# A change to a kernel

A Trainium2 kernel in raw Bass for eight cores. Each change is traced through the code before it is run; then its result is given, and at the end why.

## The inputs

From the reference program:

~~~python
kernel_name = 'mk_seq_preln_d1_jaxref_2048_2ab35a'
def setup_inputs(seed: int = 0):
    np.random.seed(seed)
    _w = jnp.asarray
    def _L0_attn_setup():
        import jax, jax.numpy as jnp
        import numpy as np
        D_MODEL = 2048
        N_QUERY = 4
        N_HEAD = 8
        D_HEAD = D_MODEL // (N_QUERY * N_HEAD)
        D_KV = D_HEAD * N_HEAD
        BATCH, SEQ = (2, 2048)
        key = jax.random.key(seed)
        ks = jax.random.split(key, 5)
        w_scale = 1.0 / np.sqrt(D_MODEL).astype(np.float32)
        x = jax.random.normal(ks[0], (BATCH, SEQ, D_MODEL), jnp.float32)
        Wq = jax.random.normal(ks[1], (D_MODEL, D_MODEL), jnp.float32) * w_scale
        Wk = jax.random.normal(ks[2], (D_KV, D_MODEL), jnp.float32) * w_scale
        Wv = jax.random.normal(ks[3], (D_KV, D_MODEL), jnp.float32) * w_scale
        memory = jax.random.normal(ks[4], (D_KV, D_KV), jnp.float32) * 0.02
        memory_norm = jnp.ones((D_KV, 1), jnp.float32)
        memory_weight = jnp.ones((1,), jnp.float32)
        return dict(x=x, Wq=Wq, Wk=Wk, Wv=Wv, memory=memory, memory_norm=memory_norm, memory_weight=memory_weight)
    _L0_attn_in = _L0_attn_setup()
    def _L0_ffn_setup():
        import jax, jax.numpy as jnp
        import numpy as np
        HIDDEN = 2048
        INTER = 8192
        B, S = (4, 1024)
        def _qmatmul(x, w_int8, scale):
            y = jnp.einsum('bsh,ho->bso', x, w_int8.astype(x.dtype))
            return y * scale
        key = jax.random.key(seed)
        ks = jax.random.split(key, 7)
        x = jax.random.normal(ks[0], (B, S, HIDDEN), dtype=jnp.float32)
        w_gate = jax.random.randint(ks[1], (HIDDEN, INTER), -128, 128, dtype=jnp.int32).astype(jnp.int8)
        w_up = jax.random.randint(ks[2], (HIDDEN, INTER), -128, 128, dtype=jnp.int32).astype(jnp.int8)
        w_down = jax.random.randint(ks[3], (INTER, HIDDEN), -128, 128, dtype=jnp.int32).astype(jnp.int8)
        s_gate = jax.random.uniform(ks[4], (INTER,), dtype=jnp.float32) * 0.02 + 0.001
        s_up = jax.random.uniform(ks[5], (INTER,), dtype=jnp.float32) * 0.02 + 0.001
        s_down = jax.random.uniform(ks[6], (HIDDEN,), dtype=jnp.float32) * 0.02 + 0.001
        return {'x': x, 'w_gate': w_gate, 'w_up': w_up, 'w_down': w_down, 's_gate': s_gate, 's_up': s_up, 's_down': s_down}
    _L0_ffn_in = _L0_ffn_setup()
    _d = {
        "L0_attn_x": _L0_attn_in["x"],
        "L0_attn_Wq": _L0_attn_in["Wq"],
        "L0_attn_Wk": _L0_attn_in["Wk"],
        "L0_attn_Wv": _L0_attn_in["Wv"],
        "L0_attn_memory": _L0_attn_in["memory"],
        "L0_attn_memory_norm": _L0_attn_in["memory_norm"],
        "L0_attn_memory_weight": _L0_attn_in["memory_weight"],
        "L0_ffn_w_gate": _L0_ffn_in["w_gate"],
        "L0_ffn_w_up": _L0_ffn_in["w_up"],
        "L0_ffn_w_down": _L0_ffn_in["w_down"],
        "L0_ffn_s_gate": _L0_ffn_in["s_gate"],
        "L0_ffn_s_up": _L0_ffn_in["s_up"],
        "L0_ffn_s_down": _L0_ffn_in["s_down"],
    }
    _x0 = _d["L0_attn_x"]
    _d["L0_attn_x"] = jax.random.normal(jax.random.fold_in(jax.random.key(seed), 1), (4, 2048, 2048), dtype=_x0.dtype)
    del _x0
    return _d
~~~

## The kernel

This version passes the check below.

~~~python
import contextlib
import numpy as np
import ml_dtypes
import concourse.bass as bass
import concourse.mybir as mybir
from concourse.bass_utils import run_bass_kernel_spmd
F32 = mybir.dt.float32
BF16 = mybir.dt.bfloat16
I8 = mybir.dt.int8
I32 = mybir.dt.int32
AF = mybir.ActivationFunctionType
ALU = mybir.AluOpType
AX = mybir.AxisListType
BF = ml_dtypes.bfloat16
D = 2048
INTER = 8192
EPS = 1e-5
RD = 1.0 / 2048.0
HALF_EXP = 0x1FBD1DF5
BOUND = -1.05 / 8.0
SEM_NAMES = (
    "const", "wv", "wk", "memw", "xs0", "xs1", "xs2", "x1a", "x1b", "out",
    "ring0", "ring1", "ring2", "ring3",
    "bn", "sqrt", "apply", "tr", "trev", "kv", "kvfree", "ksq", "qsq", "vinit", "wcol", "csu",
    "fdone", "ffree", "bias", "sc", "ex", "av", "avfree", "num", "rcp", "pt", "padd", "stat",
    "emin", "eexp", "sigma", "tm", "var2", "sqrt2", "ln2", "th", "fuse", "y", "dve", "pool", "accz",
)
MEM_AT = {6: (0, 0), 9: (0, 1), 12: (0, 2), 15: (0, 3), 22: (1, 0), 25: (1, 1), 28: (1, 2), 31: (1, 3)}
ELU_AT = {p - 1: m for p, m in MEM_AT.items()}
STAT_AT = {7: (0, 0), 10: (0, 1), 13: (0, 2), 16: (0, 3), 23: (1, 0), 26: (1, 1), 29: (1, 2)}
LS_AT = 17
LN2_AT = (18, 19, 20)
V_LS = 24
V_LN = 28
def group_size(key):
    return {"q": 16, "g": 16, "u": 16, "d": 16, "md": 4, "mf": 4}.get(key[0], 1)
def pair_groups(P):
    b, i2 = divmod(P, 16)
    j = i2 + 2
    m = MEM_AT.get(P)
    md = [("md",) + m] if m else []
    mf = [("mf",) + m + (fc,) for fc in range(4)] if m else []
    if b == 0 and j < 16:
        return ([("qn", j - 1, 1)] + md + [("q", j, 0)] + mf[0:2] + [("q", j, 1)] + mf[2:4] + [("qn", j, 0)])
    if P == 14:
        return [("qn", 15, 1)]
    if P == LS_AT:
        return [("ls", 0, 0), ("ls", 0, 1)]
    return md + mf
def ffn_groups(b):
    out = []
    for qt in range(4):
        for it in range(16):
            out += [("g", b, qt, it), ("u", b, qt, it)]
        out += [("d", b, qt, dch) for dch in range(16)]
    return out
PRO_KN = [("kn", m) for m in range(10)]
POST = [("q", 0, 0), ("kn", 10), ("q", 0, 1), ("kn", 11), ("kn", 12), ("qn", 0, 0), ("q", 1, 0), ("kn", 13),
        ("kn", 14), ("kn", 15), ("q", 1, 1), ("qn", 0, 1), ("qn", 1, 0)]
PAIRS = [pair_groups(P) for P in range(32)]
FFN = [ffn_groups(0), ffn_groups(1)]
FFN_ORDER = FFN[0][:V_LS] + [("ls", 1, 0), ("ls", 1, 1)] + FFN[0][V_LS:] + FFN[1]
ORDER = PRO_KN + POST + [g for p in PAIRS for g in p] + FFN_ORDER
GI = {g: i for i, g in enumerate(ORDER)}
FV = {g: v for v, g in enumerate(FFN[0] + FFN[1])}
QI = {(j, b): 2 * j + b for j in range(16) for b in range(2)}
MI = {m: i for i, m in enumerate(MEM_AT.values())}
def steps_of(groups):
    parts = [(g, c) for g in groups for c in range(group_size(g))]
    n = len(parts)
    return [parts[k * n // 16:(k + 1) * n // 16] for k in range(16)]
FILL = [steps_of(p) for p in PAIRS]
DONE = [[g for g, c in FILL[P][k] if c == group_size(g) - 1] for P in range(32) for k in range(16)]
def av_step(kt):
    return {11: 14, 12: 15, 13: 15, 14: 16, 15: 17}.get(kt, kt + 4)
AV_AT = {}
for _P in range(32):
    for _kt in range(16):
        AV_AT.setdefault(16 * _P + av_step(_kt), []).append((_P, _kt))
KV = []
for _i in range(16):
    KV.append(("v", _i))
    if _i % 4 == 3:
        KV += [("k", _i // 4, kc) for kc in range(4)]
KVI = {g: i for i, g in enumerate(KV)}
def unit_of(key):
    return key[1] if key[0] == "q" else 16 + FV[key]
def slot_of(unit):
    return (unit + 2) % 4
def freed_by(unit):
    return ("q", unit, 1) if unit < 16 else (FFN[0] + FFN[1])[unit - 16]
def build_nc():
    nc = bass.Bass("TRN2", target_bir_lowering=False)
    x_d = nc.dram_tensor("x", [2048, D], F32, kind="ExternalInput").ap()
    xt_d = nc.dram_tensor("xt", [16, 128, 1024], F32, kind="ExternalInput").ap()
    wqt_d = nc.dram_tensor("wqt", [16, 128, 2048], F32, kind="ExternalInput").ap()
    wkt_d = nc.dram_tensor("wkt", [4, 128, 2048], F32, kind="ExternalInput").ap()
    wvt_d = nc.dram_tensor("wvt", [128, 8192], F32, kind="ExternalInput").ap()
    mem_d = nc.dram_tensor("memi", [128, 2048], F32, kind="ExternalInput").ap()
    mnorm_d = nc.dram_tensor("mnorm", [128, 512], F32, kind="ExternalInput").ap()
    mw_d = nc.dram_tensor("mw", [128, 1], F32, kind="ExternalInput").ap()
    wf_d = nc.dram_tensor("wf8", [192, 128, 2048], I8, kind="ExternalInput").ap()
    sg_d = nc.dram_tensor("sg", [128, 64], F32, kind="ExternalInput").ap()
    su_d = nc.dram_tensor("su", [128, 64], F32, kind="ExternalInput").ap()
    sd_d = nc.dram_tensor("sd", [128, 16], F32, kind="ExternalInput").ap()
    eyeb_d = nc.dram_tensor("eyeb", [128, 128], BF16, kind="ExternalInput").ap()
    blk_d = nc.dram_tensor("blk", [128, 128], BF16, kind="ExternalInput").ap()
    ones_d = nc.dram_tensor("ones", [128, 128], F32, kind="ExternalInput").ap()
    yt_d = nc.dram_tensor("yt", [16, 128, 1024], F32, kind="ExternalOutput").ap()
    with contextlib.ExitStack() as es:
        def sbt(n, shp, dt):
            return es.enter_context(nc.sbuf_tensor(n, shp, dt))
        def pst(n):
            return es.enter_context(nc.psum_tensor(n, [128, 512], F32))
        eyeb = sbt("eyeb_s", [128, 128], BF16)
        blk = sbt("blk_s", [128, 128], BF16)
        ones = sbt("ones_s", [128, 128], F32)
        mem_s = sbt("mem_s", [128, 4, 512], BF16)
        mnorm = sbt("mnorm_s", [128, 4, 128], BF16)
        mw_s = sbt("mw_s", [128, 1], F32)
        wcol = sbt("wcol", [128, 2], F32)
        epsc = sbt("epsc", [128, 1], F32)
        sg_s = sbt("sg_s", [128, 64], F32)
        su_s = sbt("su_s", [128, 64], F32)
        sd_s = sbt("sd_s", [128, 16], F32)
        bias_s = sbt("bias_s", [128, 64], F32)
        kmq = sbt("kmq", [128, 16], F32)
        kmax = sbt("kmax", [128, 4], F32)
        qm = sbt("qm", [128, 1], F32)
        bnd = sbt("bnd", [128, 1], F32)
        bst = sbt("bst", [128, 2, 24], F32)
        stat = sbt("stat", [128, 2, 8], F32)
        k_fm = sbt("k_fm", [128, 4, 2048], BF16)
        v_tm = sbt("v_tm", [128, 16, 4, 192], BF16)
        q0 = sbt("q0", [128, 16, 512], BF16)
        q1 = sbt("q1", [128, 16, 512], BF16)
        x1a = sbt("x1a", [128, 16, 512], F32)
        x1b = sbt("x1b", [128, 16, 512], F32)
        fused = sbt("fused", [128, 16, 512], BF16)
        ring = sbt("ring", [128, 4, 2048], BF16)
        et = sbt("et", [128, 10, 512], BF16)
        sigma = sbt("sigma", [128, 4, 512], BF16)
        sqb = sbt("sqb", [128, 2, 512], BF16)
        num = sbt("num", [128, 512], BF16)
        den = sbt("den", [128, 512], F32)
        rm = sbt("rm", [128, 512], F32)
        tm = sbt("tm", [128, 2, 512], F32)
        pt = sbt("pt", [128, 512], F32)
        acc = sbt("acc", [128, 2, 512], F32)
        sbank = [pst("ps%d" % i) for i in range(4)]
        avb = [pst("pav0"), pst("pav1")]
        fbank = [pst("pf0"), pst("pf1")]
        tbank = [avb[h][:].bitcast(BF16) for h in range(2)]
        S = {k: es.enter_context(nc.semaphore("s_" + k)) for k in SEM_NAMES}
        qs = [q0, q1]
        x1s = [x1a, x1b]
        lnown = x1b[:].bitcast(BF16).rearrange("p a (h t) -> p (a h) t", h=2)
        lnoth = x1a[:].bitcast(BF16).rearrange("p a (h t) -> p (a h) t", h=2)
        lnq = [lnown[:, 0:16, :], lnown[:, 16:32, :], lnoth[:, 0:16, :], lnoth[:, 16:32, :]]
        wv = q1
        wk = fused[:].rearrange("p a t -> p (a t)").rearrange("p (j f) -> p j f", f=2048)
        ring_flat = ring[:].rearrange("p s f -> p (s f)").bitcast(F32)
        xstage = [ring_flat[:, 0:2048], ring_flat[:, 2048:4096],
                  q0[:].rearrange("p a t -> p (a t)").bitcast(F32)[:, 2048:4096]]
        ringw = [ring[:, s, :].rearrange("p (c m) -> p c m", m=128) for s in range(4)]
        lnst = [et[:, 4 * s:4 * s + 4, :].rearrange("p a t -> p (a t)") for s in range(2)]
        th = et[:, 8:10, :].rearrange("p a t -> p (a t)").bitcast(F32)
        ga = sqb[:, 0, :]
        sig32 = sigma[:].rearrange("p a t -> p (a t)").bitcast(F32)
        nmean = sig32[:, 0:512]
        rstd = sig32[:, 512:1024]
        v_ev = v_tm[:].rearrange("p i a (c d) -> p i a c d", d=64)
        def run_pe(t):
            def transposes(i):
                t.wait_ge(S["apply"], i + 1)
                for h in range(2):
                    if i > 0:
                        t.wait_ge(S["trev"], 2 * i - 1 + h)
                    for c in range(8):
                        cc = 8 * h + c
                        ins = t.transpose(tbank[h][:, c * 128:(c + 1) * 128],
                                          lnst[i % 2][:, cc * 128:(cc + 1) * 128], eyeb[:])
                    ins.then_inc(S["tr"], 1)
            def project_v(i):
                gi = KVI["v", i]
                if i == 0:
                    t.wait_ge(S["wv"], 16)
                t.wait_ge(S["trev"], 2 * i + 2)
                if gi >= 4:
                    t.wait_ge(S["kvfree"], gi - 3)
                for c in range(16):
                    ins = t.matmul(sbank[gi % 4][:], lnq[i // 4][:, c, (i % 4) * 128:(i % 4 + 1) * 128],
                                   wv[:, c, :], start=(c == 0), stop=(c == 15))
                ins.then_inc(S["kv"], 1)
            def project_k(qt, kc):
                gi = KVI["k", qt, kc]
                if qt == 0 and kc == 0:
                    t.wait_ge(S["wk"], 64)
                t.wait_ge(S["kvfree"], gi - 3)
                for c in range(16):
                    ins = t.matmul(sbank[gi % 4][:], wk[:, kc, c * 128:(c + 1) * 128], lnq[qt][:, c, :],
                                   start=(c == 0), stop=(c == 15))
                ins.then_inc(S["kv"], 1)
            def part(key, c):
                kind = key[0]
                gi = GI[key]
                bank = fbank[gi % 2][:]
                n = group_size(key)
                if c == 0 and gi >= 2:
                    t.wait_ge(S["ffree"], gi - 1)
                if kind in ("q", "g", "u", "d"):
                    unit = unit_of(key)
                    if c == 0:
                        t.wait_ge(S["ring%d" % slot_of(unit)], 16 * (unit // 4 + 1))
                    w = ringw[slot_of(unit)][:, c, :]
                    if kind == "q":
                        rhs = lnq[key[2]][:, c, :]
                    elif kind in ("g", "u"):
                        if c == 0 and key[2:] == (0, 0) and kind == "g":
                            t.wait_ge(S["ln2"], 16 * (key[1] + 1))
                        rhs = qs[key[1]][:, c, :]
                    else:
                        if key[3] == 0:
                            t.wait_ge(S["fuse"], 64 * key[1] + 16 * key[2] + c + 1)
                        rhs = fused[:, c, :]
                elif kind == "kn":
                    t.wait_ge(S["ksq"], key[1] + 1)
                    w, rhs = blk[:], sigma[:, key[1] % 4, :]
                elif kind == "qn":
                    t.wait_ge(S["qsq"], QI[key[1:]] + 1)
                    w, rhs = blk[:], sqb[:, key[2], :]
                elif kind == "md":
                    if c == 0:
                        t.wait_ge(S["sigma"], 4 * MI[key[1:3]] + 4)
                    w, rhs = mnorm[:, c, :], sigma[:, c, :]
                elif kind == "mf":
                    w, rhs = mem_s[:, c, key[3] * 128:(key[3] + 1) * 128], sigma[:, c, :]
                else:
                    t.wait_ge(S["stat"], 16 * (key[1] + 1))
                    w, rhs = ones[:], acc[:, key[2], :]
                ins = t.matmul(bank, w, rhs, start=(c == 0), stop=(c == n - 1))
                if c == n - 1:
                    ins.then_inc(S["fdone"], 1)
            def group(key):
                for c in range(group_size(key)):
                    part(key, c)
            def scores(P, k):
                n = 16 * P + k
                kc = P % 4
                q = qs[P // 16]
                if k == 0:
                    t.wait_ge(S["ffree"], GI["q", P % 16, P // 16] + 1)
                if n == 0:
                    t.wait_ge(S["kvfree"], 32)
                if n >= 2:
                    t.wait_ge(S["ex"], 2 * (n - 1))
                t.matmul(sbank[2 * (n % 2)][:], k_fm[0:64, kc, k * 128:(k + 1) * 128], q[0:64, P % 16, :],
                         start=True, stop=True, tile_position=(0, 0))
                t.matmul(sbank[2 * (n % 2) + 1][:], k_fm[64:128, kc, k * 128:(k + 1) * 128], q[64:128, P % 16, :],
                         start=True, stop=True, tile_position=(64, 0)).then_inc(S["sc"], 1)
            def attend(P, kt):
                n = 16 * P + kt
                for s in range(2):
                    t.wait_ge(S["ex"], 2 * n + s + 1)
                    if kt == 0 and P > 0:
                        t.wait_ge(S["avfree"], 2 * P - 1 + s)
                    t.matmul(avb[s][:], v_tm[:, kt, P % 4, 64 * s:64 * s + 128], et[:, (2 * n + s) % 10, :],
                             start=(kt == 0), stop=(kt == 15)).then_inc(S["av"], 1)
            t.wait_ge(S["const"], 16 * 7)
            t.wait_ge(S["memw"], 32)
            transposes(0)
            for i in range(16):
                if i < 15:
                    transposes(i + 1)
                project_v(i)
                if i >= 6:
                    group(("kn", i - 6))
                if i % 4 == 3:
                    for kc in range(4):
                        project_k(i // 4, kc)
            for key in POST:
                group(key)
            t.wait_ge(S["trev"], 32)
            t.wait_ge(S["vinit"], 1)
            for P in range(32):
                for k in range(16):
                    scores(P, k)
                    for key, c in FILL[P][k]:
                        part(key, c)
                    for Pa, kt in AV_AT.get(16 * P + k, ()):
                        attend(Pa, kt)
            for at, key in enumerate(FFN_ORDER):
                group(key)
                if at == 0:
                    attend(31, 14)
                    attend(31, 15)
        def run_dve(v):
            n_own = [0]
            def own(ins):
                n_own[0] += 1
                ins.then_inc(S["dve"], 1)
                return n_own[0]
            v.memset(epsc[:], EPS)
            v.memset(v_tm[:, :, :, 64:128], 1.0).then_inc(S["vinit"], 1)
            v.wait_ge(S["wcol"], 1)
            v.tensor_scalar(out=wcol[:, 1:2], in0=wcol[:, 0:1], scalar1=-1.0, scalar2=1.0,
                            op0=ALU.mult, op1=ALU.add).then_inc(S["csu"], 1)
            v.tensor_scalar(out=sg_s[:], in0=sg_s[:], scalar1=0.5, scalar2=None,
                            op0=ALU.mult).then_inc(S["csu"], 1)
            v.wait_ge(S["csu"], 2)
            v.tensor_tensor(su_s[:], su_s[:], sg_s[:], ALU.mult).then_inc(S["csu"], 1)
            def st(i, c):
                return stat[:, i % 2, c:c + 1]
            def moments(i):
                v.wait_ge(S["xs%d" % (i % 3)], 16 * (i // 3 + 1))
                for c in range(4):
                    ins = v.bn_stats(bst[:, i % 2, 6 * c:6 * c + 6], xstage[i % 3][:, c * 512:(c + 1) * 512])
                n = own(ins)
                v.wait_ge(S["dve"], n)
                v.bn_aggr(stat[:, i % 2, 0:2], bst[:, i % 2, :]).then_inc(S["bn"], 1)
            def normalize(i):
                v.wait_ge(S["sqrt"], i + 1)
                n = own(v.reciprocal(st(i, 3), st(i, 2)))
                v.wait_ge(S["dve"], n)
                n = own(v.scalar_tensor_tensor(out=st(i, 4), in0=st(i, 0), scalar=-1.0, in1=st(i, 3),
                                               op0=ALU.mult, op1=ALU.mult))
                if i >= 2:
                    v.wait_ge(S["tr"], 2 * i - 2)
                v.wait_ge(S["dve"], n)
                v.tensor_scalar(out=lnst[i % 2], in0=xstage[i % 3], scalar1=st(i, 3), scalar2=st(i, 4),
                                op0=ALU.mult, op1=ALU.add).then_inc(S["apply"], 1)
            def k_square(m):
                qt, kc = divmod(m, 4)
                if m >= 4:
                    v.wait_ge(S["fdone"], GI["kn", m - 4] + 1)
                v.wait_ge(S["kvfree"], KVI["k", qt, kc] + 1)
                kk = k_fm[:, kc, qt * 512:(qt + 1) * 512]
                v.tensor_tensor(sigma[:, kc, :], kk, kk, ALU.mult).then_inc(S["ksq"], 1)
            def bias_of(j, b, n):
                P = 16 * b + j
                v.wait_ge(S["ffree"], n)
                n = own(v.tensor_tensor(bnd[:], qm[:], kmax[:, j % 4:j % 4 + 1], ALU.mult))
                v.wait_ge(S["dve"], n)
                n = own(v.tensor_scalar(out=bnd[:].bitcast(I32), in0=bnd[:].bitcast(I32), scalar1=1, scalar2=None,
                                        op0=ALU.logical_shift_right))
                v.wait_ge(S["dve"], n)
                n = own(v.tensor_scalar(out=bnd[:].bitcast(I32), in0=bnd[:].bitcast(I32), scalar1=HALF_EXP,
                                        scalar2=None, op0=ALU.add))
                v.wait_ge(S["dve"], n)
                for s in range(2):
                    for to in range(2):
                        ins = v.tensor_scalar(out=bias_s[64 * to:64 * to + 64, 2 * P + s:2 * P + s + 1],
                                              in0=bnd[64 * s:64 * s + 64, :], scalar1=BOUND, scalar2=None,
                                              op0=ALU.mult)
                ins.then_inc(S["bias"], 1)
            def evacuate(key):
                kind = key[0]
                gi = GI[key]
                bank = fbank[gi % 2][:]
                v.wait_ge(S["fdone"], gi + 1)
                if kind == "kn":
                    m = key[1]
                    v.reduce_max(kmq[:, (m % 4) * 4 + m // 4:(m % 4) * 4 + m // 4 + 1], bank,
                                 axis=AX.X).then_inc(S["ffree"], 1)
                    if m >= 12:
                        v.wait_ge(S["ffree"], gi + 1)
                        own(v.reduce_max(kmax[:, m - 12:m - 11], kmq[:, (m - 12) * 4:(m - 12) * 4 + 4], axis=AX.X))
                elif kind == "q":
                    j, b = key[1:]
                    if j == 0 and b == 1:
                        v.wait_ge(S["kv"], 32)
                    v.tensor_copy(qs[b][:, j, :], bank).then_inc(S["ffree"], 1)
                    if j > 0:
                        v.wait_ge(S["fdone"], GI["qn", j - 1, b] + 1)
                    v.wait_ge(S["ffree"], gi + 1)
                    v.tensor_tensor(sqb[:, b, :], qs[b][:, j, :], qs[b][:, j, :], ALU.mult).then_inc(S["qsq"], 1)
                elif kind == "qn":
                    j, b = key[1:]
                    v.wait_ge(S["dve"], n_own[0])
                    v.reduce_max(qm[:], bank, axis=AX.X).then_inc(S["ffree"], 1)
                    bias_of(j, b, gi + 1)
                elif kind == "md":
                    for c in range(4):
                        ins = v.reciprocal(rm[:, c * 128:(c + 1) * 128], bank[:, c * 128:(c + 1) * 128])
                    ins.then_inc(S["ffree"], 1)
                    v.wait_ge(S["ffree"], gi + 1)
                elif kind == "mf":
                    at = 4 * MI[key[1:3]] + key[3]
                    if at >= 2:
                        v.wait_ge(S["padd"], at - 1)
                    v.scalar_tensor_tensor(out=tm[:, at % 2, :], in0=bank, scalar=wcol[:, 0:1], in1=rm[:],
                                           op0=ALU.mult, op1=ALU.mult).then_inc(S["ffree"], 1)
                elif kind == "ls":
                    if key[2] == 0:
                        v.tensor_scalar(out=nmean, in0=bank, scalar1=-RD, scalar2=None,
                                        op0=ALU.mult).then_inc(S["ffree"], 1)
                    else:
                        v.tensor_scalar(out=rstd, in0=bank, scalar1=RD, scalar2=EPS,
                                        op0=ALU.mult, op1=ALU.add).then_inc(S["ffree"], 1)
                        v.wait_ge(S["ffree"], gi + 1)
                        n = own(v.tensor_tensor(rm[:], nmean, nmean, ALU.mult))
                        v.wait_ge(S["dve"], n)
                        v.tensor_tensor(rstd, rstd, rm[:], ALU.subtract).then_inc(S["var2"], 1)
                elif kind == "g":
                    v.wait_ge(S["th"], 64 * key[1] + 16 * key[2] + key[3] + 1)
                    v.scalar_tensor_tensor(out=ga, in0=th, scalar=1.0, in1=bank, op0=ALU.add,
                                           op1=ALU.mult).then_inc(S["ffree"], 1)
                elif kind == "u":
                    b, qt, it = key[1:]
                    v.wait_ge(S["ffree"], gi)
                    v.scalar_tensor_tensor(out=fused[:, it, :], in0=bank,
                                           scalar=su_s[:, 16 * qt + it:16 * qt + it + 1], in1=ga,
                                           op0=ALU.mult, op1=ALU.mult).then_inc(S["fuse"], 1)
                    v.wait_ge(S["fuse"], 64 * b + 16 * qt + it + 1)
                    v.engine_nop().then_inc(S["ffree"], 1)
                else:
                    b, qt, dch = key[1:]
                    v.scalar_tensor_tensor(out=x1s[b][:, dch, :], in0=bank, scalar=sd_s[:, dch:dch + 1],
                                           in1=x1s[b][:, dch, :], op0=ALU.mult, op1=ALU.add
                                           ).then_inc(S["ffree"], 1)
            def av_out(P):
                if P > 0:
                    v.wait_ge(S["pt"], P)
                v.wait_ge(S["av"], 32 * P + 31)
                v.tensor_scalar(out=num[0:64, :], in0=avb[0][0:64, :], scalar1=wcol[0:64, 1:2], scalar2=None,
                                op0=ALU.mult).then_inc(S["num"], 1)
                v.tensor_copy(den[0:64, :], avb[0][64:128, :]).then_inc(S["avfree"], 1)
                v.wait_ge(S["av"], 32 * P + 32)
                v.tensor_scalar(out=num[64:128, :], in0=avb[1][64:128, :], scalar1=wcol[64:128, 1:2], scalar2=None,
                                op0=ALU.mult).then_inc(S["num"], 1)
                v.tensor_copy(den[64:128, :], avb[1][0:64, :]).then_inc(S["avfree"], 1)
            def den_part(P, c):
                if c == 0:
                    v.wait_ge(S["avfree"], 2 * P + 2)
                v.reciprocal(den[:, c * 128:(c + 1) * 128], den[:, c * 128:(c + 1) * 128]).then_inc(S["rcp"], 1)
            def elu_min(m, i4):
                b, qg = m
                if i4 == 0:
                    prev = MI[m] - 1
                    if prev >= 0:
                        v.wait_ge(S["fdone"], GI[("mf",) + list(MI)[prev] + (3,)] + 1)
                    else:
                        v.wait_ge(S["fdone"], GI["kn", 15] + 1)
                    if b == 1 and qg == 0:
                        v.wait_ge(S["ln2"], 16)
                v.tensor_scalar(out=sigma[:, i4, :], in0=qs[b][:, 4 * qg + i4, :], scalar1=0.0, scalar2=None,
                                op0=ALU.min).then_inc(S["emin"], 1)
            def elu_max(m, i4):
                b, qg = m
                v.wait_ge(S["eexp"], 4 * MI[m] + i4 + 1)
                v.scalar_tensor_tensor(out=sigma[:, i4, :], in0=sigma[:, i4, :], scalar=-1.0,
                                       in1=qs[b][:, 4 * qg + i4, :], op0=ALU.add, op1=ALU.max
                                       ).then_inc(S["sigma"], 1)
            def ln2_scale(b):
                v.wait_ge(S["sqrt2"], b + 1)
                for c in range(4):
                    n = own(v.reciprocal(rstd[:, c * 128:(c + 1) * 128], rstd[:, c * 128:(c + 1) * 128]))
                v.wait_ge(S["dve"], n)
                n = own(v.tensor_tensor(nmean, nmean, rstd, ALU.mult))
                v.wait_ge(S["dve"], n)
            def ln2_chunk(b, c):
                if c == 0:
                    v.wait_ge(S["padd"], 16 * (b + 1))
                n = own(v.tensor_tensor(tm[:, c % 2, :], x1s[b][:, c, :], rstd, ALU.mult))
                v.wait_ge(S["dve"], n)
                v.tensor_tensor(qs[b][:, c, :], tm[:, c % 2, :], nmean, ALU.add).then_inc(S["ln2"], 1)
            v.wait_ge(S["const"], 16 * 7)
            moments(0)
            for i in range(16):
                if i < 15:
                    moments(i + 1)
                normalize(i)
                if i >= 8:
                    evacuate(("kn", i - 8))
                if i >= 5:
                    k_square(i - 5)
            evacuate(("kn", 8))
            evacuate(("kn", 9))
            for m in range(11, 14):
                k_square(m)
            for key in POST:
                evacuate(key)
                if key in (("kn", 10), ("kn", 11)):
                    k_square(key[1] + 4)
            for P in range(32):
                elu = ELU_AT.get(P)
                for k in range(16):
                    for key in DONE[16 * P + k]:
                        evacuate(key)
                    if P > 0:
                        if k == 1:
                            av_out(P - 1)
                        if 4 <= k < 8:
                            den_part(P - 1, k - 4)
                    if elu and 8 <= k < 12:
                        elu_min(elu, k - 8)
                    if elu and 10 <= k < 14:
                        elu_max(elu, k - 10)
                    if P == LS_AT and k == 15:
                        ln2_scale(0)
                    if P in LN2_AT and k >= 10:
                        c = 6 * LN2_AT.index(P) + k - 10
                        if c < 16:
                            ln2_chunk(0, c)
            for at, key in enumerate(FFN_ORDER):
                evacuate(key)
                if at == 0:
                    av_out(31)
                if 1 <= at < 5:
                    den_part(31, at - 1)
                if at == V_LN:
                    ln2_scale(1)
                if V_LN < at <= V_LN + 16:
                    ln2_chunk(1, at - V_LN - 1)
        def run_act(a):
            a.wait_ge(S["const"], 16 * 7)
            a.activation(wcol[:, 0:1], mw_s[:], AF.Sigmoid).then_inc(S["wcol"], 1)
            def root(i):
                a.wait_ge(S["bn"], i + 1)
                a.activation(stat[:, i % 2, 2:3], stat[:, i % 2, 1:2], AF.Sqrt, bias=epsc[:]).then_inc(S["sqrt"], 1)
            def tile_out(i):
                for h in range(2):
                    a.wait_ge(S["tr"], 2 * i + h + 1)
                    a.activation(lnq[i // 4][:, 8 * h:8 * h + 8, (i % 4) * 128:(i % 4 + 1) * 128],
                                 tbank[h].rearrange("p (c t) -> p c t", t=128), AF.Copy).then_inc(S["trev"], 1)
            def kv_out(key):
                gi = KVI[key]
                a.wait_ge(S["kv"], gi + 1)
                if key[0] == "v":
                    a.activation(v_ev[:, key[1], :, 0:3:2, :],
                                 sbank[gi % 4][:].rearrange("p (a c d) -> p a c d", c=2, d=64),
                                 AF.Copy).then_inc(S["kvfree"], 1)
                else:
                    a.activation(k_fm[:, key[2], key[1] * 512:(key[1] + 1) * 512], sbank[gi % 4][:],
                                 AF.Copy).then_inc(S["kvfree"], 1)
            a.wait_ge(S["vinit"], 1)
            root(0)
            for i in range(16):
                if i < 15:
                    root(i + 1)
                tile_out(i)
                if i > 0:
                    kv_out(("v", i - 1))
                    if (i - 1) % 4 == 3:
                        for kc in range(4):
                            kv_out(("k", (i - 1) // 4, kc))
            kv_out(("v", 15))
            for kc in range(4):
                kv_out(("k", 3, kc))
            for P in range(32):
                b, j = divmod(P, 16)
                elu = ELU_AT.get(P)
                for k in range(16):
                    n = 16 * P + k
                    if k == 0:
                        a.wait_ge(S["bias"], QI[j, b] + 1)
                    a.wait_ge(S["sc"], n + 1)
                    for s in range(2):
                        if n >= 5:
                            a.wait_ge(S["av"], 2 * (n - 5) + s + 1)
                        a.activation(et[:, (2 * n + s) % 10, :], sbank[2 * (n % 2) + s][:], AF.Exp,
                                     bias=bias_s[:, 2 * P + s:2 * P + s + 1], scale=0.125).then_inc(S["ex"], 1)
                    if elu and 9 <= k < 13:
                        a.wait_ge(S["emin"], 4 * MI[elu] + k - 9 + 1)
                        a.activation(sigma[:, k - 9, :], sigma[:, k - 9, :], AF.Exp).then_inc(S["eexp"], 1)
                    if P == LS_AT and k == 15:
                        a.wait_ge(S["var2"], 1)
                        a.activation(rstd, rstd, AF.Sqrt).then_inc(S["sqrt2"], 1)
            a.wait_ge(S["csu"], 3)
            for key in FFN_ORDER:
                if key[0] == "g":
                    b, qt, it = key[1:]
                    a.wait_ge(S["fdone"], GI[key] + 1)
                    if GI[key] > GI["g", 0, 0, 0]:
                        a.wait_ge(S["ffree"], GI[key] - 1)
                    a.activation(th, fbank[GI[key] % 2][:], AF.Tanh,
                                 scale=sg_s[:, 16 * qt + it:16 * qt + it + 1]).then_inc(S["th"], 1)
                elif key == ("ls", 1, 1):
                    a.wait_ge(S["var2"], 2)
                    a.activation(rstd, rstd, AF.Sqrt).then_inc(S["sqrt2"], 1)
        def run_pool(g):
            n_own = [0]
            def own(ins):
                n_own[0] += 1
                ins.then_inc(S["pool"], 1)
                return n_own[0]
            def load(unit):
                s = slot_of(unit)
                if unit < 4:
                    g.wait_ge(S["apply"], 14 if s >= 2 else 16)
                else:
                    g.wait_ge(S["fdone"], GI[freed_by(unit - 4)] + 1)
                src = wqt_d[unit] if unit < 16 else wf_d[(unit - 16) % 192]
                g.dma_start(out=ring[:, s, :], in_=src, single_packet=True).then_inc(S["ring%d" % s], 16)
            def pair_sum(P):
                b, c = divmod(P, 16)
                if c == 0:
                    g.wait_ge(S["x1a" if b == 0 else "x1b"], 16)
                g.wait_ge(S["num"], 2 * P + 2)
                g.wait_ge(S["rcp"], 4 * P + 4)
                g.wait_ge(S["pool"], n_own[0])
                n_mem = sum(1 for p in MEM_AT if p <= P)
                n_mom = sum(1 for p in STAT_AT if p <= P)
                if n_mem:
                    g.wait_ge(S["padd"], 4 * n_mem)
                if n_mom:
                    g.wait_ge(S["stat"], 4 * n_mom)
                g.tensor_tensor(pt[:], num[:], den[:], ALU.mult).then_inc(S["pt"], 1)
                g.wait_ge(S["pt"], P + 1)
                own(g.tensor_tensor(x1s[b][:, c, :], x1s[b][:, c, :], pt[:], ALU.add))
            def mem_sum(m):
                b, qg = m
                for fc in range(4):
                    at = 4 * MI[m] + fc
                    g.wait_ge(S["ffree"], GI["mf", b, qg, fc] + 1)
                    g.wait_ge(S["pool"], n_own[0])
                    c = 4 * qg + fc
                    g.tensor_tensor(x1s[b][:, c, :], x1s[b][:, c, :], tm[:, at % 2, :],
                                    ALU.add).then_inc(S["padd"], 1)
            def moments(m):
                b, qg = m
                if m == (1, 0):
                    g.wait_ge(S["fdone"], GI["ls", 0, 1] + 1)
                    g.memset(acc[:], 0.0).then_inc(S["accz"], 1)
                g.wait_ge(S["accz"], b + 1)
                g.wait_ge(S["padd"], 4 * MI[m] + 4)
                for c in range(4 * qg, 4 * qg + 4):
                    g.wait_ge(S["pool"], n_own[0])
                    if c > 0:
                        g.wait_ge(S["stat"], 16 * b + c)
                    xc = x1s[b][:, c, :]
                    own(g.tensor_tensor(pt[:], xc, xc, ALU.mult))
                    own(g.tensor_tensor(acc[:, 0, :], acc[:, 0, :], xc, ALU.add))
                    g.wait_ge(S["pool"], n_own[0])
                    g.tensor_tensor(acc[:, 1, :], acc[:, 1, :], pt[:], ALU.add).then_inc(S["stat"], 1)
            g.dma_start(out=wv[:].rearrange("p c f -> p (c f)"), in_=wvt_d[:], single_packet=True
                        ).then_inc(S["wv"], 16)
            for kc in range(4):
                g.dma_start(out=wk[:, kc, :], in_=wkt_d[kc], single_packet=True).then_inc(S["wk"], 16)
            g.dma_start(out=mem_s[:].rearrange("p c f -> p (c f)"), in_=mem_d[:]).then_inc(S["memw"], 16)
            g.dma_start(out=mnorm[:].rearrange("p c f -> p (c f)"), in_=mnorm_d[:]).then_inc(S["memw"], 16)
            g.memset(acc[:], 0.0).then_inc(S["accz"], 1)
            for unit in range(4):
                load(unit)
            for P in range(32):
                if P < 16:
                    load(P + 4)
                if P > 0:
                    pair_sum(P - 1)
                if P in MEM_AT:
                    mem_sum(MEM_AT[P])
                if P in STAT_AT:
                    moments(STAT_AT[P])
            for unit in range(20, 400):
                load(unit)
                if unit == 21:
                    pair_sum(31)
                    moments((1, 3))
        def run_sync(y):
            for dst, src in ((eyeb, eyeb_d), (blk, blk_d), (ones, ones_d), (sg_s, sg_d), (su_s, su_d),
                             (sd_s, sd_d), (mw_s, mw_d)):
                y.dma_start(out=dst[:], in_=src[:]).then_inc(S["const"], 16)
            for i in range(16):
                if i >= 3:
                    y.wait_ge(S["apply"], i - 2)
                y.dma_start(out=xstage[i % 3], in_=x_d[i * 128:(i + 1) * 128, :]).then_inc(S["xs%d" % (i % 3)], 16)
            y.wait_ge(S["kv"], 32)
            y.dma_start(out=x1a[:], in_=xt_d[:, :, 0:512].rearrange("c p t -> p c t")).then_inc(S["x1a"], 16)
            y.wait_ge(S["fdone"], GI["q", 15, 1] + 1)
            y.dma_start(out=x1b[:], in_=xt_d[:, :, 512:1024].rearrange("c p t -> p c t")).then_inc(S["x1b"], 16)
            for b in range(2):
                for dch in range(16):
                    y.wait_ge(S["ffree"], GI["d", b, 3, dch] + 1)
                    y.dma_start(out=yt_d[dch, :, b * 512:(b + 1) * 512], in_=x1s[b][:, dch, :]
                                ).then_inc(S["out"], 16)
            y.wait_ge(S["out"], 16 * 32)
        with nc.Block() as block:
            block.tensor(run_pe)
            block.vector(run_dve)
            block.scalar(run_act)
            block.sync(run_sync)
            block.gpsimd(run_pool)
    return nc
_NC_CACHE = []
def kernel(L0_attn_x, L0_attn_Wq, L0_attn_Wk, L0_attn_Wv, L0_attn_memory,
           L0_attn_memory_norm, L0_attn_memory_weight, L0_ffn_w_gate,
           L0_ffn_w_up, L0_ffn_w_down, L0_ffn_s_gate, L0_ffn_s_up,
           L0_ffn_s_down):
    x = np.asarray(L0_attn_x, np.float32)
    Wq = np.asarray(L0_attn_Wq, np.float32)
    Wk = np.asarray(L0_attn_Wk, np.float32)
    Wv = np.asarray(L0_attn_Wv, np.float32)
    memory = np.asarray(L0_attn_memory, np.float32)
    mnorm = np.asarray(L0_attn_memory_norm, np.float32)
    mw = np.asarray(L0_attn_memory_weight, np.float32)
    wg8 = np.asarray(L0_ffn_w_gate, np.int8)
    wu8 = np.asarray(L0_ffn_w_up, np.int8)
    wd8 = np.asarray(L0_ffn_w_down, np.int8)
    sg = np.asarray(L0_ffn_s_gate, np.float32)
    su = np.asarray(L0_ffn_s_up, np.float32)
    sd = np.asarray(L0_ffn_s_down, np.float32)
    wqt = np.ascontiguousarray(
        Wq.T.reshape(16, 128, 16, 128).transpose(2, 1, 0, 3).reshape(16, 128, 2048))
    wkt = np.ascontiguousarray(
        Wk.T.reshape(16, 128, 4, 128).transpose(2, 1, 0, 3).reshape(4, 128, 2048))
    wvt = np.ascontiguousarray(
        Wv.T.reshape(16, 128, 512).transpose(1, 0, 2).reshape(128, 8192))
    memt = np.ascontiguousarray(
        memory.reshape(4, 128, 512).transpose(1, 0, 2).reshape(128, 2048))
    mnt = np.ascontiguousarray(np.broadcast_to(
        mnorm[:, 0].reshape(4, 128).T.reshape(128, 4, 1), (128, 4, 128)).reshape(128, 512))
    mwb = np.ascontiguousarray(np.broadcast_to(mw.reshape(1, 1), (128, 1)))
    wgt = wg8.reshape(16, 128, 64, 128).transpose(2, 1, 0, 3).reshape(4, 16, 1, 128, 2048)
    wut = wu8.reshape(16, 128, 64, 128).transpose(2, 1, 0, 3).reshape(4, 16, 1, 128, 2048)
    wgu = np.concatenate([wgt, wut], axis=2).reshape(4, 32, 128, 2048)
    wdt = wd8.reshape(4, 16, 128, 16, 128).transpose(0, 3, 2, 1, 4).reshape(4, 16, 128, 2048)
    wf8 = np.ascontiguousarray(np.concatenate([wgu, wdt], axis=1).reshape(192, 128, 2048))
    sgt = np.ascontiguousarray(sg.reshape(64, 128).T)
    sut = np.ascontiguousarray(su.reshape(64, 128).T)
    sdt = np.ascontiguousarray(sd.reshape(16, 128).T)
    eyeb = np.eye(128, dtype=BF)
    blk = np.zeros((128, 128), BF)
    blk[0:64, 0:64] = 1
    blk[64:128, 64:128] = 1
    ones = np.ones((128, 128), np.float32)
    if not _NC_CACHE:
        _NC_CACHE.append(build_nc())
    nc = _NC_CACHE[0]
    in_maps = []
    for core in range(8):
        b, h = core // 2, core % 2
        xb = x[b]
        if h == 0:
            xc = xb
        else:
            xc = np.concatenate([xb[1024:2048], xb[0:1024]], axis=0)
        xt = np.ascontiguousarray(xc[0:1024].T.reshape(16, 128, 1024))
        in_maps.append(dict(
            x=np.ascontiguousarray(xc), xt=xt, wqt=wqt, wkt=wkt, wvt=wvt, memi=memt,
            mnorm=mnt, mw=mwb, wf8=wf8, sg=sgt, su=sut, sd=sdt,
            eyeb=eyeb, blk=blk, ones=ones))
    res = run_bass_kernel_spmd(nc, in_maps, core_ids=list(range(8)))
    out = np.empty((4, 2048, 2048), np.float32)
    for core in range(8):
        b, h = core // 2, core % 2
        yt = np.asarray(res.results[core]["yt"], np.float32)
        out[b, h * 1024:(h + 1) * 1024, :] = yt.reshape(2048, 1024).T
    return out
~~~

## The check

Each version is built for the chip and then run in the instruction-level simulator with its race detector on. The run must end, and the outputs must be finite and agree with the reference within bounds. A version can fail by a data race, a semaphore race, a deadlock, NaN or inf, wrong values, a read of memory that it has not written, or a refusal by the build. The simulator fills memory that was never written with NaN and refuses most reads of bytes that still belong to an earlier tile.

## Change 1, to the kernel above

~~~diff
--- before.py
+++ after.py
@@ -19,7 +19,7 @@
 HALF_EXP = 0x1FBD1DF5
 BOUND = -1.05 / 8.0
 SEM_NAMES = (
-    "const", "wv", "wk", "memw", "xs0", "xs1", "xs2", "x1a", "x1b", "out",
+    "eye", "mw", "const", "wv0", "wv1", "wv2", "wv3", "wk", "memw", "xs0", "xs1", "xs2", "x1a", "x1b", "out",
     "ring0", "ring1", "ring2", "ring3",
     "bn", "sqrt", "apply", "tr", "trev", "kv", "kvfree", "ksq", "qsq", "vinit", "wcol", "csu",
     "fdone", "ffree", "bias", "sc", "ex", "av", "avfree", "num", "rcp", "pt", "padd", "stat",
@@ -183,12 +183,12 @@
                     ins.then_inc(S["tr"], 1)
             def project_v(i):
                 gi = KVI["v", i]
-                if i == 0:
-                    t.wait_ge(S["wv"], 16)
                 t.wait_ge(S["trev"], 2 * i + 2)
                 if gi >= 4:
                     t.wait_ge(S["kvfree"], gi - 3)
                 for c in range(16):
+                    if i == 0 and c % 4 == 0:
+                        t.wait_ge(S["wv%d" % (c // 4)], 16)
                     ins = t.matmul(sbank[gi % 4][:], lnq[i // 4][:, c, (i % 4) * 128:(i % 4 + 1) * 128],
                                    wv[:, c, :], start=(c == 0), stop=(c == 15))
                 ins.then_inc(S["kv"], 1)
@@ -224,6 +224,8 @@
                             t.wait_ge(S["fuse"], 64 * key[1] + 16 * key[2] + c + 1)
                         rhs = fused[:, c, :]
                 elif kind == "kn":
+                    if key[1] == 0:
+                        t.wait_ge(S["const"], 16 * 5)
                     t.wait_ge(S["ksq"], key[1] + 1)
                     w, rhs = blk[:], sigma[:, key[1] % 4, :]
                 elif kind == "qn":
@@ -231,6 +233,7 @@
                     w, rhs = blk[:], sqb[:, key[2], :]
                 elif kind == "md":
                     if c == 0:
+                        t.wait_ge(S["memw"], 32)
                         t.wait_ge(S["sigma"], 4 * MI[key[1:3]] + 4)
                     w, rhs = mnorm[:, c, :], sigma[:, c, :]
                 elif kind == "mf":
@@ -266,8 +269,7 @@
                         t.wait_ge(S["avfree"], 2 * P - 1 + s)
                     t.matmul(avb[s][:], v_tm[:, kt, P % 4, 64 * s:64 * s + 128], et[:, (2 * n + s) % 10, :],
                              start=(kt == 0), stop=(kt == 15)).then_inc(S["av"], 1)
-            t.wait_ge(S["const"], 16 * 7)
-            t.wait_ge(S["memw"], 32)
+            t.wait_ge(S["eye"], 16)
             transposes(0)
             for i in range(16):
                 if i < 15:
@@ -302,13 +304,6 @@
                 return n_own[0]
             v.memset(epsc[:], EPS)
             v.memset(v_tm[:, :, :, 64:128], 1.0).then_inc(S["vinit"], 1)
-            v.wait_ge(S["wcol"], 1)
-            v.tensor_scalar(out=wcol[:, 1:2], in0=wcol[:, 0:1], scalar1=-1.0, scalar2=1.0,
-                            op0=ALU.mult, op1=ALU.add).then_inc(S["csu"], 1)
-            v.tensor_scalar(out=sg_s[:], in0=sg_s[:], scalar1=0.5, scalar2=None,
-                            op0=ALU.mult).then_inc(S["csu"], 1)
-            v.wait_ge(S["csu"], 2)
-            v.tensor_tensor(su_s[:], su_s[:], sg_s[:], ALU.mult).then_inc(S["csu"], 1)
             def st(i, c):
                 return stat[:, i % 2, c:c + 1]
             def moments(i):
@@ -464,7 +459,6 @@
                 n = own(v.tensor_tensor(tm[:, c % 2, :], x1s[b][:, c, :], rstd, ALU.mult))
                 v.wait_ge(S["dve"], n)
                 v.tensor_tensor(qs[b][:, c, :], tm[:, c % 2, :], nmean, ALU.add).then_inc(S["ln2"], 1)
-            v.wait_ge(S["const"], 16 * 7)
             moments(0)
             for i in range(16):
                 if i < 15:
@@ -482,6 +476,15 @@
                 evacuate(key)
                 if key in (("kn", 10), ("kn", 11)):
                     k_square(key[1] + 4)
+            v.wait_ge(S["wcol"], 1)
+            v.tensor_scalar(out=wcol[:, 1:2], in0=wcol[:, 0:1], scalar1=-1.0, scalar2=1.0,
+                            op0=ALU.mult, op1=ALU.add).then_inc(S["csu"], 1)
+            v.wait_ge(S["const"], 16 * 5)
+            v.tensor_scalar(out=sg_s[:], in0=sg_s[:], scalar1=0.5, scalar2=None,
+                            op0=ALU.mult).then_inc(S["csu"], 1)
+            v.wait_ge(S["csu"], 2)
+            v.tensor_tensor(su_s[:], su_s[:], sg_s[:], ALU.mult).then_inc(S["csu"], 1)
+            v.wait_ge(S["csu"], 3)
             for P in range(32):
                 elu = ELU_AT.get(P)
                 for k in range(16):
@@ -513,7 +516,7 @@
                 if V_LN < at <= V_LN + 16:
                     ln2_chunk(1, at - V_LN - 1)
         def run_act(a):
-            a.wait_ge(S["const"], 16 * 7)
+            a.wait_ge(S["mw"], 16)
             a.activation(wcol[:, 0:1], mw_s[:], AF.Sigmoid).then_inc(S["wcol"], 1)
             def root(i):
                 a.wait_ge(S["bn"], i + 1)
@@ -633,8 +636,10 @@
                     own(g.tensor_tensor(acc[:, 0, :], acc[:, 0, :], xc, ALU.add))
                     g.wait_ge(S["pool"], n_own[0])
                     g.tensor_tensor(acc[:, 1, :], acc[:, 1, :], pt[:], ALU.add).then_inc(S["stat"], 1)
-            g.dma_start(out=wv[:].rearrange("p c f -> p (c f)"), in_=wvt_d[:], single_packet=True
-                        ).then_inc(S["wv"], 16)
+            for c in range(4):
+                g.dma_start(out=wv[:, 4 * c:4 * c + 4, :].rearrange("p c f -> p (c f)"),
+                            in_=wvt_d[:, c * 2048:(c + 1) * 2048], single_packet=True).then_inc(S["wv%d" % c], 16)
+            g.wait_ge(S["wv3"], 16)
             for kc in range(4):
                 g.dma_start(out=wk[:, kc, :], in_=wkt_d[kc], single_packet=True).then_inc(S["wk"], 16)
             g.dma_start(out=mem_s[:].rearrange("p c f -> p (c f)"), in_=mem_d[:]).then_inc(S["memw"], 16)
@@ -657,10 +662,12 @@
                     pair_sum(31)
                     moments((1, 3))
         def run_sync(y):
-            for dst, src in ((eyeb, eyeb_d), (blk, blk_d), (ones, ones_d), (sg_s, sg_d), (su_s, su_d),
-                             (sd_s, sd_d), (mw_s, mw_d)):
-                y.dma_start(out=dst[:], in_=src[:]).then_inc(S["const"], 16)
+            y.dma_start(out=mw_s[:], in_=mw_d[:]).then_inc(S["mw"], 16)
+            y.dma_start(out=eyeb[:], in_=eyeb_d[:]).then_inc(S["eye"], 16)
             for i in range(16):
+                if i == 3:
+                    for dst, src in ((blk, blk_d), (ones, ones_d), (sg_s, sg_d), (su_s, su_d), (sd_s, sd_d)):
+                        y.dma_start(out=dst[:], in_=src[:]).then_inc(S["const"], 16)
                 if i >= 3:
                     y.wait_ge(S["apply"], i - 2)
                 y.dma_start(out=xstage[i % 3], in_=x_d[i * 128:(i + 1) * 128, :]).then_inc(S["xs%d" % (i % 3)], 16)
~~~

### Trace

1. The hunks, in order.
   - `SEM_NAMES`: adds `eye`, `mw`, `wv0`..`wv3`; drops `wv`.
   - `project_v`: for i == 0 the single `wv` wait becomes four waits inside the c loop.
   - `part`, kind `kn`: key 0 waits `const` 80.
   - `part`, kind `md`: c == 0 waits `memw` 32.
   - PE start: the waits on `const` 112 and `memw` 32 become `eye` 16.
   - DVE start: the `wcol`/`sg_s`/`su_s` block is removed, as is `const` 112 before `moments(0)`.
   - DVE after `POST`: that block returns with `const` 80 and a closing `csu` 3.
   - ACT start: `const` 112 becomes `mw` 16.
   - Pool: the `wvt_d` load becomes four DMAs, followed by a wait on `wv3`.
   - SP: `mw_s` and `eyeb` go first, each on its own semaphore; the other five constants go at i == 3.

2. Semaphore names. The old tuple holds 10 + 4 + 12 + 12 + 13 = 51 names, and the new one 56. The Trainium skill gives 256 semaphores per core. Does any line still name `S["wv"]`? Its two users were `project_v` and the Pool load, and both are rewritten with `"wv%d"` for 0 to 3. Every new name used is in the tuple.

3. The split load of `wv`, which is `q1`, [128, 16, 512] BF16. For c = 0 the destination is `wv[:, 0:4, :]`, merged to 2048 adjacent elements per partition, and the source is columns 0..2047 of `wvt_d`. For c = 3 they are chunks 12..15 and columns 6144..8191. The four pieces cover 8192 columns without overlap, in the old order. The F32 to BF16 cast stays on gpsimd, where the Trainium skill's DMA page requires a cast to be issued. Each piece is [128, 2048] with `single_packet=True`, the shape of each `wkt_d[kc]` load. Operands are legal.

4. Who reads `wv`, and after which wait? At i = 0 PE waits `wv0` at c = 0, `wv1` at c = 4, `wv2` at c = 8 and `wv3` at c = 12, each for 16. Chunk c lies in piece c // 4, so each matmul follows its own piece. Each semaphore has one DMA, so a value of 16 cannot be filled by another transfer. For i = 1..15 PE has already passed all four waits. The waits sit inside one accumulation group in `sbank[0]`, with `start` at c = 0 and `stop` at c = 15. No other PE matmul falls between, and ACT reads only after the `kv` increment at c = 15. The group is intact.

5. Is `q1` overwritten later in safe order? The first write is `evacuate(("q", 0, 1))`, which waits `kv` 32. That count needs all 32 projections, hence every `wv` matmul, and PE had passed all four DMA semaphores before the first `kv` increment. Writes are ordered after loads and reads.

6. Pool's new `g.wait_ge(S["wv3"], 16)`. Can it hang? The four DMAs ahead of it wait for nothing. Afterwards come `wk`, `memw`, the `acc` memset and `load(0..3)`. PE needs `wk` 64 first in `project_k(0, 0)`, and Pool reaches that without help from PE. Pool uses `wv3` only as a delay, and PE waits on each. The loop's `c` is at the level of `run_pool`; `pair_sum`, `mem_sum` and `moments` assign their own `c`. This closes.

7. `eyeb`. Its first reader is `transposes(0)`, after `eye` 16, set by one DMA. Did the removed `const` 112 cover other PE operands? These are `blk` (kinds `kn`, `qn`) and `ones` (kind `ls`). `ORDER` begins with `("kn", 0)`, issued at i = 6, and that now waits `const` 80. The first `qn` is in `POST` and the first `ls` at P = 17, both later on PE. Five DMAs of 16 make exactly 80, so the wait is met only when all five have landed. This covers `blk` and `ones`.

8. `mem_s` and `mnorm`. The first reader is at P = 6: `pair_groups(6)` has b = 0, j = 8 and yields `qn`, `md`, `q`, two `mf`, and so on. `md` at c = 0 waits `memw` 32, the total of the two DMAs, so `mnorm` is loaded. The first `mf` follows on PE, so `mem_s` is too. For P ≥ 17 the list is `md + mf`, with the same order. No path issues `mf` before the first `md`.

9. ACT start. `mw_s` is read by the sigmoid after `mw` 16. What else did ACT read under the old `const` wait? `epsc` is a DVE memset; ACT waits `vinit` 1 and then `bn` 1 before `root(0)`, both raised by later DVE instructions. `sg_s` is read by Tanh after `csu` 3. Nothing is uncovered.

10. DVE before the moved block. `moments(0)` waits `xs0` 16; `normalize`, `k_square` and the `POST` evacuations read `stat`, `xstage`, `k_fm`, `kmq`, `kmax`, `qm` and PSUM. None reads `wcol`, `sg_s`, `su_s` or `sd_s`. The dropped `const` wait leaves no unguarded operand here.

11. The moved block. `wcol[:, 1:2]` is computed from column 0 after `wcol` 1, raised by ACT's first activation (`csu` to 1). `sg_s` is halved after `const` 80 (`csu` to 2). `csu` 2 needs both increments, so the halving is complete before the product with `su_s`. That raises `csu` to 3 and DVE waits for it. Are two increments from one engine on `csu` a semaphore race? Both thresholds are exact totals of everything issued before them, all from DVE, so no other increment can stand in. Clean.

12. Later readers of those values. `av_out(0)` at P = 1, k = 1 reads `wcol[:, 1:2]`; the first `mf` reads column 0; `u` reads `su_s`; `d` reads `sd_s`. All are after `csu` 3 and `const` 80 on DVE. Tanh on ACT sees the halved `sg_s` through `csu` 3. The block runs once, so 0.5·sg and 0.5·sg·su keep their values.

13. Is there a cycle through the moved waits? DVE at the end of `POST` needs `wcol`, which ACT raises before its loop, and `const`, whose five DMAs SP issues at i == 3 ahead of `wait_ge(S["apply"], 1)`. PE's `const` wait rests on the same lines. SP issues x tiles 0, 1 and 2 without a wait, so `apply` 1 can be reached. ACT's `csu` 3 comes after its attention loop, and DVE reaches the block without needing that loop: `POST` on DVE needs only PE's `POST` groups and the `kv` chain. No cycle.

14. Timing shifts. `xstage[2]` lies in the upper half of `q0` and the other two in `ring`; moving constants around the x loads touches none of them. `load` keeps its `apply` 14 and 16 waits, and `wk` in `fused` has its own `wk` 64 wait. Values of `xs`, `apply` and `trev` are unaltered.

15. Weighing. No fault was found. The riskiest new access is the first `project_v` reading `wv` pieces as they land, closed by `t.wait_ge(S["wv%d" % (c // 4)], 16)` with one semaphore per DMA. Next is `blk` under `const`, closed by `16 * 5` against exactly five DMAs. The remaining doubt is small and lies in the builder's treatment of waits inside an accumulation group, on which the Trainium skill states no restriction. The forecast is a pass.

Verdict before the run: it passes the check (chance of passing: 95 in 100).

### Result

The version passed the check. It also gave the right result on a Trainium2 chip.

## Why change 1 passed

A near version failed with a semaphore race:

~~~text
SemaphoreRace: PE (I-84) waits for semaphore $103 s_wv >= 16, which can be met by Pool (I-18850) (incremented it to 16) and also by Pool (I-18853) (incremented it to 64): on hardware the wait may pass after either.
~~~

From that version to this one:

~~~diff
--- before.py
+++ after.py
@@ -20,5 +20,5 @@
 BOUND = -1.05 / 8.0
 SEM_NAMES = (
-    "eye", "mw", "const", "wv", "wk", "memw", "xs0", "xs1", "xs2", "x1a", "x1b", "out",
+    "eye", "mw", "const", "wv0", "wv1", "wv2", "wv3", "wk", "memw", "xs0", "xs1", "xs2", "x1a", "x1b", "out",
     "ring0", "ring1", "ring2", "ring3",
     "bn", "sqrt", "apply", "tr", "trev", "kv", "kvfree", "ksq", "qsq", "vinit", "wcol", "csu",
@@ -189,5 +189,5 @@
                 for c in range(16):
                     if i == 0 and c % 4 == 0:
-                        t.wait_ge(S["wv"], 4 * c + 16)
+                        t.wait_ge(S["wv%d" % (c // 4)], 16)
                     ins = t.matmul(sbank[gi % 4][:], lnq[i // 4][:, c, (i % 4) * 128:(i % 4 + 1) * 128],
                                    wv[:, c, :], start=(c == 0), stop=(c == 15))
@@ -639,6 +639,6 @@
             for c in range(4):
                 g.dma_start(out=wv[:, 4 * c:4 * c + 4, :].rearrange("p c f -> p (c f)"),
-                            in_=wvt_d[:, c * 2048:(c + 1) * 2048], single_packet=True).then_inc(S["wv"], 16)
-            g.wait_ge(S["wv"], 64)
+                            in_=wvt_d[:, c * 2048:(c + 1) * 2048], single_packet=True).then_inc(S["wv%d" % c], 16)
+            g.wait_ge(S["wv3"], 16)
             for kc in range(4):
                 g.dma_start(out=wk[:, kc, :], in_=wkt_d[kc], single_packet=True).then_inc(S["wk"], 16)
~~~

The place most likely to break is the split `wv` load. PE now starts the first projection while later pieces may still be in flight, so each matmul needs proof that its own piece has landed. Two printed lines give it: `.then_inc(S["wv%d" % c], 16)` on each DMA, and `t.wait_ge(S["wv%d" % (c // 4)], 16)` at c = 0, 4, 8 and 12. Each semaphore receives one DMA, so 16 has one meaning.

The near version put all four DMAs on one `wv` and waited for `4 * c + 16`, that is 16, 32, 48 and 64. The message says PE's wait for `s_wv >= 16` can be met by I-18850, which brought it to 16, and also by I-18853, which brought it to 64. Nothing ordered the four completions, so a count of 16 did not name piece 0. The deciding rule is in the message and in the Trainium skill's DMA page: DMAs in flight sharing a semaphore can fill a partial count with each other's increments.

The shared `const` (five DMAs, 80) and `memw` (two, 32) remain sound because their waits ask for the full total.

The trace in hindsight. The forecast was right. Step 4 decided it: "Each semaphore has one DMA, so a value of 16 cannot be filled by another transfer" is exactly what the near version lacked. Steps 7, 8 and 11 close the other moved waits by full totals: 5 × 16 = 80, 2 × 16 = 32, and 3 for `csu`. Recounted, the old tuple has 10 + 4 + 12 + 12 + 13 = 51 names; five more gives 56, as step 2 says. One detail of step 8 is false: `pair_groups` does not return `md + mf` for every P ≥ 17, since P = 17 (`LS_AT`) returns the two `ls` groups, and P = 15 already takes the `md + mf` return. Its conclusion stands, because no path issues `mf` before the first `md`. Step 6 rightly says that Pool uses `wv3` only as a delay and that PE waits on each. Step 15's doubt about waits inside an accumulation group is settled for this kernel by the simulator pass and the separate chip run.

To carry over. When one DMA is split so that a consumer can start on early pieces, check that each partial wait has a semaphore fed by that piece alone, or that every increment the wait does not count is ordered after the wait or after the increments it counts; a semaphore shared by DMAs that may be in flight together supports only a wait for their full total.
